# A change to a kernel

A Trainium2 kernel in raw Bass. Each change is traced through the code before it is run; then its result is given, and at the end why.

## The inputs

The reference program's inputs, by name, type and shape:

~~~text
L0_attn_x: float32 [8, 512, 256]
L0_attn_w_qkv: float32 [256, 768]
L0_attn_b_qkv: float32 [768]
L0_attn_w_out: float32 [256, 256]
L0_attn_b_out: float32 [256]
L0_ffn_wqkv: float32 [2, 256, 1536]
L0_ffn_q_scale: float32 [2, 64]
L0_ffn_k_scale: float32 [2, 64]
L0_ffn_wo: float32 [2, 512, 256]
L0_ffn_ln_g: float32 [2, 256]
L0_ffn_ln_b: float32 [2, 256]
L0_ffn_w1: float32 [2, 256, 1364]
L0_ffn_b1: float32 [2, 1364]
L0_ffn_w2: float32 [2, 682, 256]
L0_ffn_b2: float32 [2, 256]
~~~

## The kernel

This version passes the check below. Parts that the changes do not touch are left out, as marked.

~~~python
from contextlib import ExitStack
from dataclasses import dataclass
import numpy as np
import concourse.bass as bass
from concourse import mybir
F32 = mybir.dt.float32
F32R = mybir.dt.float32r
BF16 = mybir.dt.bfloat16
ALU = mybir.AluOpType
ACT = mybir.ActivationFunctionType
AX = mybir.AxisListType
P = 128
NEG = -1.0e30
MADE = 15
LN_EPS = 1e-5
NB, S, DM = 8, 512, 256
TB = S // P
KT = DM // P
AH, AD = 16, 16
HP = 4
AG = AH // HP
FH, FD = 8, 64
INNER = FH * FD
HID = 682
DEPTH = 2
def wait_apart(eng, K, sem, value):
    if not isinstance(value, int):
        value = eng.snap(eng.to_reg(value))
        eng.wait_ge(K["made"], MADE)
    eng.wait_ge(sem, value)
def constants(nc, ctx):
    sb = lambda name, shape, dt: ctx.enter_context(nc.sbuf_tensor(name, shape, dt))
    return {
        "half": sb("half", [P, TB], F32),
        "least": sb("least", [P, 2], F32),
        "ident": sb("ident", [P, P], F32),
        "identb": sb("identb", [P, P], BF16),
        "window": sb("window", [P, 2, P], BF16),
        "window_sw": sb("window_sw", [P, 2, P], BF16),
        "made": ctx.enter_context(nc.semaphore("const_made")),
    }
def make_constants(pool, k):
    made = k["made"]
    pool.memset(k["ident"][:, :], 0.0).then_inc(made, 1)
    pool.wait_ge(made, 1)
    pool.affine_select(out=k["ident"][:, :], in_=k["ident"][:, :], compare_op=ALU.not_equal, fill=1.0, base=0,
                       pattern=[[-1, P]], channel_multiplier=1).then_inc(made, 1)
    pool.memset(k["identb"][:, :], 0.0).then_inc(made, 1)
    pool.memset(k["window"][:, :, :], 0.0).then_inc(made, 1)
    pool.memset(k["window_sw"][:, :, :], 0.0).then_inc(made, 1)
    pool.wait_ge(made, 5)
    pool.affine_select(out=k["identb"][:, :], in_=k["identb"][:, :], compare_op=ALU.not_equal, fill=1.0, base=0,
                       pattern=[[-1, P]], channel_multiplier=1).then_inc(made, 1)
    for m, n, sign in ((k["window"], 1, -1), (k["window"], 0, 1)):
        pool.affine_select(out=m[:, n, :], in_=m[:, n, :], compare_op=ALU.is_ge, fill=NEG, base=0,
                           pattern=[[sign, P]], channel_multiplier=-sign).then_inc(made, 1)
    for at in (0, P // 2):
        pool.wait_ge(made, 8 + 4 * at // P)
        m = k["window_sw"][at:at + P // 2]
        pool.affine_select(out=m[:, 0, :], in_=m[:, 0, :], compare_op=ALU.is_ge, fill=NEG, base=at - P // 2,
                           pattern=[[1, P]], channel_multiplier=-1).then_inc(made, 1)
        pool.affine_select(out=m[:, 1, :], in_=m[:, 1, :], compare_op=ALU.is_ge, fill=NEG, base=P // 2 - at,
                           pattern=[[-1, P]], channel_multiplier=1).then_inc(made, 1)
    pool.wait_ge(made, 12)
    pool.memset(k["half"][:, :], -0.5).then_inc(made, 1)
    pool.memset(k["least"][:, 0:1], -1e-24).then_inc(made, 1)
    pool.memset(k["least"][:, 1:2], 1e-24).then_inc(made, 1)
    pool.wait_ge(made, MADE)
class Stage:
    def __init__(self, steps, ahead, opening, base, **engines):
        self.steps, self.ahead, self.opening, self.base, self.engines = steps, ahead, opening, base, engines
# ... lines 72 to 81 left out
def parse(text):
    return [(name, int(i)) for name, i in (s.rsplit(":", 1) for s in text.split())]
# ... lines 84 to 96 left out
class Banks:
    def __init__(self, nc, ctx):
        self.double = [ctx.enter_context(nc.psum_tensor(f"d{n}", [P, 2, S], F32)) for n in range(2)]
        self.single = [ctx.enter_context(nc.psum_tensor(f"b{n}", [P, S], F32)) for n in range(4)]
def shared(nc, ctx, prefix, table):
    def sem(name):
        if name not in table:
            table[name] = ctx.enter_context(nc.semaphore(prefix + name))
        return table[name]
    return sem
ROOM = 206400
PLACES = [
    dict(w=0, work=32768, xt=69632, Q=77888, K=98368, V=114752, rots=122944, xr=127040, negm=131136, mrow=135232,
         PT=140352, PS=156736, rr=162880, pick=166976, zt=172096, zh=180288, zl=188480, wo=196672),
    dict(w=131136, work=163968, xt=155712, Q=100416, K=0, V=16384, rots=200832, xr=94976, negm=40960, mrow=45056,
         PT=50688, PS=67072, rr=73216, pick=93696, zt=77312, zh=85504, zl=32768, wo=122944)]
class ZeroRows:
    def __init__(self, nc, ctx, rows):
        self.rows, self.tile = rows, ctx.enter_context(nc.sbuf_tensor("zero_row", [NB, DM // 4], F32))
        self.made, self.out = ctx.enter_context(nc.semaphore("zero_set")), ctx.enter_context(nc.semaphore("zero_out"))
    def set(self, dve):
        dve.memset(self.tile[:, :], 0.0).then_inc(self.made, 1)
    def store(self, sp):
        sp.wait_ge(self.made, 1)
        for a in self.rows:
            for c in range(0, DM, DM // 4):
                sp.dma_start(a[:, 0, c:c + DM // 4], self.tile[:, :]).then_inc(self.out, 16)
    def done(self, sp):
        sp.wait_ge(self.out, 64 * len(self.rows))
def first_attention(nc, ctx, K, at, banks, scr, w, xin, rows_out, zeros, ahead, x, w_qkv, b_qkv, w_out, b_out, dst):
    sb = lambda name, shape, dt=F32: ctx.enter_context(nc.sbuf_tensor("a_" + name, shape, dt))
    put = lambda offset, name, shape, dt=F32: at(offset, "a_" + name, shape, dt)
    sem = lambda name: ctx.enter_context(nc.semaphore("a_" + name))
# ... lines 130 to 136 left out
    ODD, SHIFT = 64, 63
    Q, Kk = put(77888, "Q", [P, AH // 2, S + P], F32R), put(98368, "K", [P, AH // 2, S], F32R)
    tri = put(205888, "tri", [P, 2, P], BF16)
    V = put(114752, "V", [P, TB, AH, 32])
    negm = sb("negm", [P, TB, AH])
    mrow = put(122944, "mrow", [HP, AG, S], F32R)
    QOFF = [0, 512, 896, 1152]
    PT = put(131136, "PT", [P, 2, HP, 1280])
# ... lines 145 to 148 left out
    NC = S // 32
    ot, on = put(196672, "ot", [P, NC, 32]), put(198720, "on", [P, NC, 32], F32R)
    zn, rc = put(200768, "zn", [P, NC, AD]), sb("rc", [P, NC])
    ztf = put(201792, "ztf", [P, S])
    zt = put(172096, "zt", [P, AG, S], F32R)
    xr = put(188480, "xr", [P, TB, DM])
    y, out = put(192576, "y", [P, TB, DM]), rows_out
    st, mv = sb("st", [P, TB, 6]), sb("mv", [P, TB, 2])
    ve, rs, nb, half = sb("ve", [P, TB]), sb("rs", [P, TB]), sb("nb", [P, TB]), K["half"]
    FB = banks.single[0:2]
    QK_IN = [FB[1], FB[0], FB[1], FB[0]]
    MT_IN = [FB[0], FB[0], FB[0], FB[1]]
    O_IN = [FB[0], FB[1], FB[1], FB[0]]
    V_IN = [FB[1], FB[1], FB[0], FB[1]]
    Y_IN = [FB[1], FB[0], FB[1], FB[0]]
    MX = banks.double
    SC = banks.single[2:4]
# ... lines 166 to 172 left out
    mx_full, max_done, sc_full, exp_done = sem("mx_full"), sem("max_done"), sem("sc_full"), sem("exp_done")
    y_full, y_done = sem("y_full"), sem("y_done")
    mt_full, mrow_done, masked = sem("mt_full"), sem("mrow_done"), sem("masked")
# ... lines 176 to 182 left out
    NF, NE = 10, 4
    PAIRS, PG = AH // 2, HP // 2
    MU, EU = PAIRS * TB, PAIRS * 3
    GM, GE = PG * TB, PG * 3
    STEPS = parse("""
# ... lines 188 to 195 left out
    FIRST = [s for s in STEPS if s[0][0] == "f"]
    OPENING = parse("""
# ... lines 198 to 202 left out
    def sync(sp):
        sp.dma_start(xin[:, :, :], x[0].rearrange("(t p) d -> p t d", p=P)).then_inc(x_in, 16)
        for k in range(KT):
            sp.dma_start(w_raw[:, k, :], w_qkv[P * k:P * k + P]).then_inc(w_loaded[k], 16)
        for n in range(2):
            sp.dma_start(bqk[:, n::2], b_qkv[DM * n:DM * n + DM].rearrange("(h p) -> p h", p=P),
                         allow_slow_non_contiguous=True).then_inc(b_loaded, 16)
        sp.dma_start(bv[:, :], b_qkv[2 * DM:].partition_broadcast(P)).then_inc(b_loaded, 16)
        sp.dma_start(bo[:, :], b_out.partition_broadcast(P)).then_inc(b_loaded, 16)
        wo_rows = w_out.rearrange("(g j d) n -> j d g n", j=HP, d=AD)
        for r in range(2 * HP):
            sp.dma_start(wo[AD * r:AD * r + AD, :, :], wo_rows[r // 2]).then_inc(wo_loaded, 16)
        def do(name, i, b):
            if name == "f_x":
                if not isinstance(b, int):
                    sp.wait_ge(front_full, (b - 1) * NF + 2)
                    sp.dma_start(xin[:, :, :], x[b].rearrange("(t p) d -> p t d", p=P)).then_inc(x_in, 16)
            elif name == "f_qe":
                sp.wait_ge(front_free, b * NE + 1 + i)
                rows = slice(P * i, P * i + P)
                for slot in (0, 2 if i % 2 else 1):
                    sp.dma_start(scr[b, rows, slot], qk_hi[:, i, :].bitcast(F32)).then_inc(parts_out[i // 2], 16)
                sp.wait_ge(lo_done, b * 4 + 1 + i)
                sp.dma_start(scr[b, rows, 1 if i % 2 else 2], qk_lo[:, i, :].bitcast(F32))                   .then_inc(parts_out[i // 2], 16)
            elif name == "f_load":
                wait_apart(sp, K, parts_out[i // 2], b * 96 + 96)
                if i == 0 and isinstance(b, int):
                    sp.wait_ge(stacks_set, 2)
                    sp.wait_ge(v_set, 5)
                if not isinstance(b, int):
                    sp.wait_ge(sc_full, 2 * ((b - 1) * EU + GE * (i + 1)))
                r0, t0 = ODD * (i % 2), 2 * (i // 2)
                for t, dst_t in ((t0, Q), (t0 + 1, Kk)):
                    first = P * t + r0
                    rows = scr[b, first:first + ODD].rearrange("(h e d) k n -> e (d k) h n", e=2, d=AD)
                    for hh in range(2):
                        at = ODD * hh
                        sp.dma_start(dst_t[at:at + 3 * AD, PG * i:PG * i + PG, 0:S].bitcast(F32), rows[hh])\
                            .then_inc(stacked[i], 16)
            elif name in ("mt", "f_mt"):
                sp.wait_ge(mrow_done, b * AG + i + 1)
                for p in range(PG):
                    sp.dma_start(Q[SHIFT:P:ODD, PG * i + p, 0:S].bitcast(F32),
                                 mrow[2 * p:2 * p + 2, i, :].bitcast(F32)).then_inc(m_in[i], 16)
            elif name == "nw":
                ahead.load(sp, ahead_raw)
                zeros.store(sp)
            elif name == "nx":
                sp.wait_ge(front_full, NB * NF)
                sp.wait_ge(stored, 16)
                ahead.first(sp)
            elif name == "nwo":
                sp.wait_ge(o_full, NB * AG)
                ahead.load_wo(sp)
            elif name == "end" and isinstance(b, int):
                sp.wait_ge(out_done, NB * TB)
                sp.dma_start(dst[NB - 1, 1:1 + S].rearrange("(t p) d -> p t d", p=P), out[:, :, :])\
                    .then_inc(ahead.last, 16)
                zeros.done(sp)
        return do
    def gpsimd(pool):
# ... lines 264 to 266 left out
        pool.affine_select(out=tri[:, 0, :], in_=tri[:, 0, :], compare_op=ALU.is_ge, fill=NEG, base=0,
                           pattern=[[1, P]], channel_multiplier=-1).then_inc(tri_set, 1)
        for n, at in enumerate((0, ODD)):
            half_rows = tri[at:at + ODD, 1, :]
            pool.wait_ge(tri_set, 2 + n)
            pool.affine_select(out=half_rows, in_=half_rows, compare_op=ALU.is_ge, fill=NEG, base=at - ODD,
                               pattern=[[1, P]], channel_multiplier=-1).then_inc(tri_set, 1)
        for n, at in enumerate((32, ODD + 32)):
            pool.memset(Kk[at:at + 32, :, :].bitcast(F32), 1.0).then_inc(stacks_set, 1)
            pool.wait_ge(stacks_set, n + 1)
        def do(name, i, b):
            if name == "xr":
                pool.wait_ge(y_done, b * TB)
                pool.dma_start(xr[:, :, :], x[b].rearrange("(t p) d -> p t d", p=P)).then_inc(xr_in, 16)
            elif name == "f_qe":
                pool.wait_ge(front_free, b * NE + 1 + i)
# ... lines 283 to 285 left out
            elif name in ("ms", "f_ms"):
                g, late = i // 2, i % 2
                wait_apart(pool, K, exp_done, 2 * (b * EU + GE * g + GE - 1 + late))
                for j in (2 * late, 2 * late + 1):
                    diag = PT[:, g % 2, :, QOFF[j]:QOFF[j] + P]
                    pool.affine_select(out=diag, in_=diag, compare_op=ALU.is_ge, fill=0.0, base=0,
                                       pattern=[[0, HP], [1, P]], channel_multiplier=-1).then_inc(masked, 1)
            elif name == "z1" and i < AG - 1:
                wait_apart(pool, K, norm, b * 8 + 2 * i + 2)
                pool.tensor_copy(on[:, :, 0:AD], zn[:, :, :]).then_inc(zn_split, 1)
                pool.wait_ge(zn_split, b * 8 + 2 * i + 1)
                pool.tensor_tensor(on[:, :, AD:2 * AD], zn[:, :, :], on[:, :, 0:AD], ALU.subtract)\
# ... lines 298 to 446 left out
    def tensor(pe):
        def split_mm(o, a_hi, a_lo, r_hi, r_lo, first, last):
            pe.matmul(o, a_hi, r_hi, start=first, stop=False)
            pe.matmul(o, a_lo, r_hi, start=False, stop=False)
            return pe.matmul(o, a_hi, r_lo, start=False, stop=last)
        def bank_wait(done, b, units, i, hh):
            if not (isinstance(b, int) and b == 0 and i == 0):
                pe.wait_ge(done, 2 * (b * units + i) + hh - 1)
        def do(name, i, b):
            if name == "f_x":
                pe.wait_ge(x_in, b * 16 + 16)
                for h in range(KT):
# ... lines 459 to 463 left out
                    if isinstance(b, int):
                        pe.wait_ge(K["made"], 2)
                    for t in range(TB):
                        m = pe.transpose(FB[h][:, P * t:P * t + P], xin[:, t, P * h:P * h + P],
# ... lines 468 to 505 left out
            elif name in ("sm", "f_sm"):
# ... lines 507 to 513 left out
                if i == 0:
                    pe.wait_ge(tri_set, 4)
                    pe.wait_ge(K["made"], MADE)
                for hh in range(2):
                    rows = slice(ODD * hh, ODD * hh + SHIFT)
# ... lines 519 to 550 left out
            elif name in ("st", "f_st"):
# ... lines 552 to 556 left out
                for hh in range(2):
                    rows = slice(ODD * hh, ODD * hh + ODD)
                    bank_wait(exp_done, b, EU, i, hh)
                    if t < 2:
                        m = pe.matmul(SC[hh][:, 0:S - P * t], Kk[rows, p, P * t:P * t + P], Q[rows, p, P * t:S],
                                      start=True, stop=True)
                    else:
                        for j in (2, 3):
                            at = 2 * P * (j - 2)
                            m = pe.matmul(SC[hh][:, at:at + 2 * P], Kk[rows, p, P * j:P * j + P],
                                          Q[rows, p, P * j:P * j + 2 * P], start=(j == 2), stop=True,
                                          skip_group_check=True)
                    m.then_inc(sc_full, 1)
            elif name == "pv":
                pe.wait_ge(masked, 4 * (b * AG + i + 1))
                if i == 0:
                    pe.wait_ge(mrow_done, b * AG + 3)
# ... lines 574 to 611 left out
class LocalWeights:
    def __init__(self, nc, ctx, lay, at, place, w, xin, x, wqkv, wo_w):
        sem = lambda name: ctx.enter_context(nc.semaphore(f"lw{lay}_" + name))
        self.nc, self.x, self.wqkv, self.wo_w, self.w = nc, x, wqkv, wo_w, w
        self.w_hi, self.w_lo = (t[:, :].rearrange("p (k n) -> p k n", k=KT) for t in w)
        self.wo_hi, self.wo_lo = (at(place["wo"] + 4096 * n, f"lw{lay}_wo{n}", [P, INNER // P, DM], F32R)
                                  for n in range(2))
        self.wo = at(place["rr"], f"lw{lay}_wo_raw", [P, INNER // P, DM], F32)
        self.xin = xin
        self.x_in, self.loaded, self.hi_done, self.lo_done = sem("x_in"), sem("loaded"), sem("hi_done"), sem("lo_done")
        self.wo_loaded = sem("wo_loaded")
        self.ready, self.last = sem("ready"), sem("last")
    def load(self, sp, raw):
        for k in range(KT):
            sp.dma_start(raw[k], self.wqkv[P * k:P * k + P]).then_inc(self.loaded, 16)
    def load_wo(self, sp):
        sp.dma_start(self.wo[:, :, :], self.wo_w.rearrange("(k p) n -> p k n", p=P)).then_inc(self.wo_loaded, 16)
    def first(self, sp):
        sp.dma_start(self.xin[:, :, :], self.x[0].rearrange("(t p) d -> p t d", p=P)).then_inc(self.x_in, 16)
    def high(self, act, raw, n):
        if n < KT:
            act.wait_ge(self.loaded, 16 * KT)
            self.nc.scalar.activation(self.w_hi[:, n, :], raw[n], ACT.Copy).then_inc(self.hi_done, 1)
        else:
            act.wait_ge(self.wo_loaded, 16)
            self.nc.scalar.activation(self.wo_hi[:, :, :], self.wo[:, :, :], ACT.Copy).then_inc(self.hi_done, 1)
    def low(self, dve, raw, n):
        dve.wait_ge(self.hi_done, n + 1)
        if n < KT:
            dve.tensor_tensor(self.w_lo[:, n, :], raw[n], self.w_hi[:, n, :], ALU.subtract).then_inc(self.lo_done, 1)
        else:
            dve.tensor_tensor(self.wo_lo[:, :, :], self.wo[:, :, :], self.wo_hi[:, :, :], ALU.subtract)\
                .then_inc(self.lo_done, 1)
def local_attention(nc, ctx, K, at, place, banks, sem, lay, before, own, ahead, rows_out, x, q_scale, k_scale, rot, dst):
    sb = lambda name, shape, dt=F32: ctx.enter_context(nc.sbuf_tensor(f"l{lay}_" + name, shape, dt))
# ... lines 647 to 655 left out
    QH, QL = (put("Q", f"Q{n}", [P, FH // 2, S + P], F32R, 10240 * n) for n in range(2))
    KH, KL = (put("K", f"K{n}", [P, FH // 2, S], F32R, 8192 * n) for n in range(2))
    LOW = 32
# ... lines 659 to 661 left out
    V = put("V", "V", [P, TB, INNER])
    ones = put("pick", "ones", [P, FD], off=1024)
    PT = put("PT", "PT", [P, 2, 2, TB, 2 * P])
    PS = put("PS", "PS", [P, 2, 2, TB - 1, P])
# ... lines 666 to 668 left out
    xr, out = put("xr", "xr", [P, TB, DM]), rows_out
    FB = [banks.double[0][:, n, :] for n in range(2)]
    MX = [banks.double[1][:, n, :] for n in range(2)]
    SC = banks.single[0:2]
    OB, SB = banks.single[2:4]
    YB = [OB, SB]
    base, end = lay * NB, lay * NB + NB
# ... lines 676 to 678 left out
    front_full, hi_done = sem("front_full"), sem("hi_done")
    front_free, v_done = sem("front_free"), sem("v_done")
    sq_done, ss_raw = sem("sq_done"), sem("ss_raw")
    log_done, inv_done = sem("log_done"), sem("inv_done")
    summed, rotated = sem("summed"), sem("rotated")
    mx_full, max_done, sc_full, exp_done = sem("mx_full"), sem("max_done"), sem("sc_full"), sem("exp_done")
    ps_done = sem("ps_done")
    mt_full, mrow_done = sem("mt_full"), sem("mrow_done")
    o_full, ln_done, rr_done, z_done = sem("o_full"), sem("ln_done"), sem("rr_done"), sem("z_done")
    zh_done, zl_done = sem("zh_done"), sem("zl_done")
    y_full, y_done = sem("y_full"), sem("y_done")
    xr_in, stored = sem("xr_in"), ahead.ready
    NF, QK_AT, T_AT, V_AT = 22, 2, 10, 18
    FREED = V_AT
    PAIRS, UNITS = FH // 2, FH // 2 * TB // 2
    STEPS = parse("""
        f_x:0 f_xe:0 sm:4 st:0 f_qk:0 f_qe:0 f_qe:1 f_qk:1 st:1 sm:5 ps:0 f_qk:2 f_iv:0 f_qe:2 ps:1 st:2
        f_qe:3 f_qk:3 st:3 sm:6 f_iv:1 f_qe:4 f_qk:4 f_qk:5 sm:7 f_qe:5 z:0 f_iv:2 zn:0 pv:0 sv:0 f_qk:6
        f_qe:6 mt:1 f_qe:7 f_qk:7 st:4 f_iv:3 pv:1 st:5 ps:2 z:1 sv:1 st:6 f_t:0 zn:1 pv:2 f_te:0 z:2 sv:2
        f_sm:0 f_te:1 f_t:1 zn:2 ps:3 st:7 f_sm:1 f_t:2 zs:0 pv:3 f_te:2 f_sm:2 zs:1 zs:2 f_te:3 f_t:3 sv:3
        f_sm:3 z:3 xr:0 f_v:0 zn:3 zs:3 f_v:1 f_mt:0 f_v:2 out:0 out:1 out:2 f_v:3 out:3""")
    FIRST = [s for s in STEPS if s[0][0] == "f"]
    def sync(sp):
        def do(name, i, b):
            if name == "rl":
                sp.dma_start(scales[:, 0, :], q_scale.partition_broadcast(P)).then_inc(rots_in, 16)
                sp.dma_start(scales[:, 1, :], k_scale.partition_broadcast(P)).then_inc(rots_in, 16)
                for signal, count in before.rots:
                    sp.wait_ge(signal, count)
                for w in range(2):
                    for c in range(2):
                        sp.dma_start(rots[:, w, c, :, :], rot[w, c].rearrange("(t p) d -> p t d", p=P))\
                            .then_inc(rots_in, 16)
            elif name == "f_x":
                if not isinstance(b, int):
                    sp.wait_ge(front_full, (b - 1) * NF + 2)
                    sp.wait_ge(own.ready, 16 * NB - 16)
                    sp.wait_ge(own.last, 16)
                    sp.dma_start(xin[:, :, :], x[b - base].rearrange("(t p) d -> p t d", p=P)).then_inc(x_in, 16)
            elif name == "xr":
                sp.wait_ge(y_done, b * TB)
                sp.wait_ge(own.ready, 16 * NB - 16)
                sp.wait_ge(own.last, 16)
                sp.dma_start(xr[:, :, :], x[b - base].rearrange("(t p) d -> p t d", p=P)).then_inc(xr_in, 16)
            elif name == "nw":
                sp.wait_ge(front_full, end * NF)
                ahead.load(sp)
            elif name == "nx":
                sp.wait_ge(front_full, end * NF)
                sp.wait_ge(stored, 16)
                ahead.load_h(sp, 0)
            elif name == "out" and i == TB - 1 and isinstance(b, int):
                sp.wait_ge(y_done, end * TB)
                sp.dma_start(dst[NB - 1, 1:1 + S].rearrange("(t p) d -> p t d", p=P), out[:, :, :])\
                    .then_inc(ahead.last, 16)
        return do
    def gpsimd(pool):
        def do(name, i, b):
# ... lines 737 to 755 left out
            elif name == "f_iv":
                n, par = b * TB + i, i % 2
                pool.wait_ge(inv_done, n + 1)
                for w in range(2):
                    pool.wait_ge(summed, 2 * n + w + 1)
                    pool.tensor_tensor(qk[:, i, w, :].rearrange("p (h d) -> p h d", d=FD),
                                       t1[:, par, w, :].rearrange("p (h d) -> p h d", d=FD),
                                       inv[:, par, FH * w:FH * w + FH].unsqueeze(2)
                                       .to_broadcast([P, FH, FD]), ALU.mult).then_inc(rotated, 1)
            elif name == "ps":
                pool.wait_ge(exp_done, 2 * (b * UNITS + 2 * i + 2))
                pool.wait_ge(o_full, b * PAIRS + max(i - 1, 0))
                pool.tensor_tensor(PS[:, i % 2], PT[:, i % 2, :, 1:TB, 0:P], PT[:, i % 2, :, 0:TB - 1, P:2 * P],
                                   ALU.add).then_inc(ps_done, 1)
            elif name == "zs":
                pool.wait_ge(zh_done, b * PAIRS + i + 1)
                pool.tensor_tensor(zl[:, i, :], zt[:, i, :], zh[:, i, :], ALU.subtract).then_inc(zl_done, 1)
            elif name == "out" and i == TB - 1 and not isinstance(b, int):
# ... lines 774 to 782 left out
    def scalar(act):
        def do(name, i, b):
# ... lines 785 to 825 left out
            elif name == "st":
                p, j = i // 2, 2 * (i % 2)
                if j == 0:
                    act.wait_ge(o_full, b * PAIRS + max(p - 1, 0))
                for hh in range(2):
                    act.wait_ge(sc_full, 2 * (b * UNITS + i) + hh + 1)
                    nq = 4 * P if j == 0 else 3 * P
                    nc.scalar.activation(PT[:, p % 2, hh, j:j + 2, :].rearrange("p j q -> p (j q)")[:, 0:nq],
                                         SC[hh][:, 0:nq], ACT.Exp, scale=8.0).then_inc(exp_done, 1)
            elif name == "zs":
                if i == 0:
                    act.wait_ge(y_full, b * TB)
                act.wait_ge(z_done, b * PAIRS + i + 1)
                nc.scalar.activation(zh[:, i, :], zt[:, i, :], ACT.Identity).then_inc(zh_done, 1)
            elif name == "z":
                act.wait_ge(o_full, b * PAIRS + i + 1)
                act.wait_ge(z_done, b * PAIRS + max(i - 1, 0))
                nc.scalar.activation(rr[:, i % 2, :], SB[:, :], ACT.Ln).then_inc(ln_done, 1)
                act.wait_ge(ln_done, b * PAIRS + i + 1)
                nc.scalar.activation(rr[:, i % 2, :], rr[:, i % 2, :], ACT.Exp, scale=-1.0).then_inc(rr_done, 1)
            elif name == "ns":
                ahead.high(act, i)
        return do
    def vector(dve):
        H2 = FD // 2
        def rotary_factors():
            dve.wait_ge(rots_in, 96 * lay + 96)
            for w in range(2):
                sc = scales[:, w:w + 1, :].to_broadcast([P, TB, FD])
                dve.tensor_tensor(rots[:, w, 0, :, :], rots[:, w, 0, :, :], sc, ALU.mult)\
                    .then_inc(rots_done, 1)
                dve.scalar_tensor_tensor(out=rots[:, w, 1, :, 0:H2], in0=rots[:, w, 1, :, 0:H2], scalar=-1.0,
                                         in1=sc[:, :, H2:FD], op0=ALU.mult, op1=ALU.mult)\
                    .then_inc(rots_done, 1)
                dve.tensor_tensor(rots[:, w, 1, :, H2:FD], rots[:, w, 1, :, H2:FD], sc[:, :, 0:H2],
                                  ALU.mult).then_inc(rots_done, 1)
            dve.wait_ge(rots_done, 6 * lay + 6)
        def do(name, i, b):
# ... lines 864 to 877 left out
            elif name == "f_qe":
                blk, w, par = i // 2, i % 2, i // 2 % 2
                if not (isinstance(b, int) and blk < 2):
                    dve.wait_ge(rotated, b * 8 + 2 * blk - 2)
                f = FB[w][:, :].rearrange("p (h d) -> p h d", d=FD)
                a = t1[:, par, w, :].rearrange("p (h d) -> p h d", d=FD)
# ... lines 884 to 899 left out
            elif name in ("sm", "f_sm"):
# ... lines 901 to 903 left out
                for hh in range(2):
                    wait_apart(dve, K, mx_full, 2 * (b * UNITS + i) + hh + 1)
                    for t in range(2):
                        mask = wide if q + t else K["window"][:, 1, :]
# ... lines 908 to 913 left out
            elif name == "zn":
                dve.wait_ge(rr_done, b * PAIRS + i + 1)
                if i == 0:
                    dve.wait_ge(y_full, b * TB)
                dve.tensor_tensor(zt[:, i, :], OB[:, :], rr[:, i % 2, :], ALU.mult).then_inc(z_done, 1)
            elif name == "out":
# ... lines 920 to 924 left out
                dve.wait_ge(y_full, b * TB + i + 1)
                dve.tensor_tensor(out[:, i, :], YB[i % 2][:, 0:DM], xr[:, i, :], ALU.add).then_inc(y_done, 1)
            elif name == "ns":
                ahead.low(dve, i)
        return do
    def tensor(pe):
        def split_mm(o, a_hi, a_lo, r_hi, r_lo, first, last):
            pe.matmul(o, a_hi, r_hi, start=first, stop=False)
            pe.matmul(o, a_lo, r_hi, start=False, stop=False)
            return pe.matmul(o, a_hi, r_lo, start=False, stop=last)
        def front_wait(b, n):
            if not (isinstance(b, int) and n < 2):
                pe.wait_ge(front_free, b * FREED + n - 1)
        def pass_wait(done, b, i):
            if isinstance(b, int) and b == 0 and i == 0:
                return
            pe.wait_ge(done, 2 * (b * UNITS + i))
        def do(name, i, b):
            if name == "banks":
# ... lines 944 to 1002 left out
            elif name in ("mt", "f_mt"):
                pe.wait_ge(max_done, 2 * (b * UNITS + 4 * i + 4))
                pe.wait_ge(ln_done, b * PAIRS + i)
                if name == "f_mt" and not isinstance(b, int):
                    pe.wait_ge(y_done, (b - 1) * TB)
# ... lines 1008 to 1012 left out
            elif name == "st":
# ... lines 1014 to 1017 left out
                if i % 4 == 0:
                    pe.wait_ge(mrow_done, b * 2 + i // 4 + 1)
                pass_wait(exp_done, b, i)
                for t in range(2):
                    j = 2 * u + t
                    key, qry = slice(P * j, P * j + P), slice(P * j, P * j + 2 * P)
                    for n, (kk, qq) in enumerate(((KH, QH), (KH, QL), (KL, QH), (pick, mrow))):
                        for hh in range(2):
                            rows = slice(FD * hh, FD * hh + FD)
                            if n < 3:
                                lhs, rhs = kk[rows, p, key], qq[rows, p, qry]
                            else:
                                lhs, rhs = kk[rows, p % 2, :], qq[rows, p // 2, qry]
                            pe.matmul(SC[hh][:, 2 * P * t:2 * P * t + 2 * P], lhs, rhs, start=(t == 0 and n == 0),
                                      stop=False, skip_group_check=True)
                for n, table in enumerate((K["window"], K["window_sw"])):
                    for blk in range(2):
                        for hh in range(2):
                            rows, at = slice(FD * hh, FD * hh + FD), FD * (hh ^ n)
                            m = pe.matmul(SC[hh][:, :].rearrange("p (t b q) -> p t b q", t=2, b=2)
                                          [:, :, blk, at:at + FD], table[rows, 1 - blk, :],
                                          K["identb"][rows, FD * hh:FD * hh + FD].unsqueeze(1)
                                          .to_broadcast([FD, 2, FD]), start=False, stop=True,
                                          skip_group_check=True)
                            if n == 1 and blk == 1:
                                m.then_inc(sc_full, 1)
            elif name == "pv":
                pe.wait_ge(exp_done, 2 * (b * UNITS + 2 * i + 2))
                pe.wait_ge(z_done, b * PAIRS + i)
                pe.wait_ge(y_done, b * TB)
                pe.wait_ge(v_done, b * TB + TB)
                for j in range(TB):
                    nq = P if j == TB - 1 else 2 * P
                    for hh in range(2):
# ... lines 1052 to 1055 left out
            elif name == "sv":
                pe.wait_ge(ps_done, b * PAIRS + i + 1)
                pe.wait_ge(ln_done, b * PAIRS + i)
                pe.wait_ge(mrow_done, b * 2 + (1 if i == 0 else 2))
                pe.wait_ge(y_done, b * TB)
# ... lines 1061 to 1069 left out
            elif name == "out":
                if i == 0:
                    pe.wait_ge(zl_done, b * PAIRS + PAIRS)
                    pe.wait_ge(own.lo_done, KT + 1)
                elif i == 1:
# ... lines 1075 to 1084 left out
    return Stage(STEPS, FIRST, FIRST, base, sync=sync, gpsimd=gpsimd, scalar=scalar, vector=vector, tensor=tensor), left
class FeedForwardWeights:
    def __init__(self, nc, ctx, lay, at, place, w, h, x, ln_g, ln_b, w1_w, b1_w, w2_w, b2_w):
        sem = lambda name: ctx.enter_context(nc.semaphore(f"mw{lay}_" + name))
        sb = lambda name, shape: ctx.enter_context(nc.sbuf_tensor(f"mw{lay}_" + name, shape, F32))
# ... lines 1090 to 1109 left out
    def load_h(self, sp, b):
        h, x = self.h, self.x
        sp.dma_start(h[:, :, 0:P], x[b, 1:1 + S, 0:P].rearrange("(t p) d -> p t d", p=P)).then_inc(self.h_in, 16)
        sp.dma_start(h[:, :, P:DM], x[b, 0:S, P:DM].rearrange("(t p) d -> p t d", p=P)).then_inc(self.h_in, 16)
    def load(self, sp):
# ... lines 1115 to 1120 left out
        for at in (0, AT):
            sp.dma_start(self.w2[at:at + TAIL, NF, :], self.w2_w[full:HID]).then_inc(self.w2_loaded, 16)
        sp.dma_start(self.w2[TAIL:TAIL + 1, NF, :], self.b2_w.unsqueeze(0)).then_inc(self.w2_loaded, 16)
        for table, vector in ((self.gam, self.ln_g), (self.bet, self.ln_b)):
            sp.dma_start(table[:, :], vector.rearrange("(k p) -> p k", p=P),
                         allow_slow_non_contiguous=True).then_inc(self.loaded, 16)
        for k in range(2):
            sp.dma_start(b1[:, k, 0:NF], self.b1_w[HID * k:HID * k + full].rearrange("(n p) -> p n", p=P),
                         allow_slow_non_contiguous=True).then_inc(self.loaded, 16)
            sp.dma_start(b1[AT * k:AT * k + TAIL, k, NF:NT], self.b1_w[HID * k + full:HID * k + HID].unsqueeze(1),
                         allow_slow_non_contiguous=True).then_inc(self.loaded, 16)
    def zero(self, pool):
        pool.memset(self.w2[:, self.NF, :], 0.0).then_inc(self.w2_zero, 1)
        pool.memset(self.mix_raw[:, :, :], 0.0).then_inc(self.mix_zero, 1)
    def mix(self, pool):
        NF, TAIL, AT, MIX = self.NF, self.TAIL, self.AT, self.MIX
        pool.wait_ge(self.w_loaded, 16)
        pool.wait_ge(self.mix_zero, 1)
        pool.tensor_copy(self.mix_raw[:, :, 0:TAIL], self.w_raw[:, :, P * NF:HID]).then_inc(self.mix_set, 1)
        pool.tensor_copy(self.mix_raw[:, :, AT:MIX], self.w_raw[:, :, HID + P * NF:2 * HID]).then_inc(self.mix_set, 1)
    def high(self, act, n):
        copy = self.nc.scalar.activation
        if n < KT:
            act.wait_ge(self.w_loaded, 16)
            copy(self.w_hi[:, n, :], self.w_raw[:, n, :], ACT.Copy).then_inc(self.hi_done, 1)
        else:
            act.wait_ge(self.mix_set, 2)
            copy(self.mix_hi[:, :, :], self.mix_raw[:, :, :], ACT.Copy).then_inc(self.hi_done, 1)
            act.wait_ge(self.w2_loaded, 64)
            NF, MIX = self.NF, self.MIX
            copy(self.w2_hi[:, 0:NF, :], self.w2[:, 0:NF, :], ACT.Copy).then_inc(self.hi_done, 1)
            copy(self.w2_hi[0:MIX, NF, :], self.w2[0:MIX, NF, :], ACT.Copy).then_inc(self.hi_done, 1)
    def low(self, dve, n):
# ... lines 1154 to 1157 left out
        else:
# ... lines 1159 to 1162 left out
            NF, MIX = self.NF, self.MIX
# ... lines 1164 to 1167 left out
def feed_forward(nc, ctx, K, at, place, raw_at, banks, sem, lay, before, own, ahead, rows_out, x, residual, dst):
    sb = lambda name, shape, dt=F32: ctx.enter_context(nc.sbuf_tensor(f"m{lay}_" + name, shape, dt))
    put = lambda spot, off, name, shape, dt=F32: at(place[spot] + off, f"m{lay}_" + name, shape, dt)
    last = residual is not None
    base, end = lay * NB, lay * NB + NB
    NF, TAIL, AT, MIX, NT = own.NF, own.TAIL, own.AT, own.MIX, own.NT
# ... lines 1174 to 1178 left out
    st, mv = sb("st", [P, TB, 6]), sb("mv", [P, TB, 2])
# ... lines 1180 to 1184 left out
    xr = put("work", 4096, "xr", [P, TB, DM])
# ... lines 1186 to 1189 left out
    FB = [banks.double[0][:, n, :] for n in range(2)]
    AB = [[banks.double[1][:, n, :] for n in range(2)], banks.single[0:2]]
    WB = [b[:, :].rearrange("p (t d) -> p t d", t=2) for b in banks.single[2:4]]
# ... lines 1193 to 1205 left out
    STEPS = parse("""
        f_n:0 w1:2 h:2 f_m:0 w2:0 w1:3 w2:1 w1:4 h:3 h:4 f_in:0 xr:0 f_t:0 w1:5 w2:2 h:5 w2:3 w2:4 f_te:0 w2:5
        y:0 f_w1:0 f_h:0 f_w1:1 fin:0 f_h:1""")
    FIRST = [s for s in STEPS if s[0] in ("f_n", "f_m", "f_in", "f_t", "f_te", "f_w1", "f_h")]
    def sync(sp):
        def do(name, i, b):
            if name == "f_in":
                sp.wait_ge(normed, b * TB)
                sp.wait_ge(own.ready, 16 * NB - 16)
                sp.wait_ge(own.last, 16)
                own.load_h(sp, b - base)
            elif name == "banks":
                sp.wait_ge(own.lo_done, KT + 3)
            elif name == "xr":
                sp.wait_ge(y_done, b * TB)
                sp.wait_ge(own.ready, 16 * NB - 16)
                sp.wait_ge(own.last, 16)
                sp.dma_start(xr[:, :, :], x[b - base, 1:1 + S].rearrange("(t p) d -> p t d", p=P))\
                    .then_inc(xr_in, 16)
                if last:
                    sp.dma_start(res[:, :, :], residual[b - base, 1:1 + S]
                                 .rearrange("(t p) d -> p t d", p=P)).then_inc(res_in, 16)
            elif name == "nw":
                sp.wait_ge(*before.sums)
                ahead.load(sp, [ahead_raw[:, k, :] for k in range(KT)])
            elif name == "nx":
                sp.wait_ge(normed, end * TB)
                sp.wait_ge(stored, 16)
                ahead.first(sp)
            elif name == "nwo":
                sp.wait_ge(w2_done, end * NT)
                ahead.load_wo(sp)
            elif name == "fin" and isinstance(b, int):
                if last:
                    sp.wait_ge(out_done, NB * TB)
                else:
                    sp.wait_ge(y_done, end * TB)
                sp.dma_start(dst[NB - 1].rearrange("(t p) d -> p t d", p=P), out[:, :, :])\
                    .then_inc(last_stored, 16)
                if last:
                    sp.wait_ge(last_stored, 16)
        return do
    def gpsimd(pool):
        def do(name, i, b):
# ... lines 1250 to 1264 left out
            elif name == "xr" and last:
                pool.wait_ge(xr_in, b * 16 + 16)
                pool.wait_ge(res_in, (b - base) * 16 + 16)
                pool.tensor_tensor(xr[:, :, :], xr[:, :, :], res[:, :, :], ALU.add).then_inc(res_done, 1)
            elif name == "y" and last:
                wait_apart(pool, K, var2_done, b - base + 1)
# ... lines 1271 to 1327 left out
    def vector(dve):
        def do(name, i, b):
            if name == "f_n":
# ... lines 1331 to 1333 left out
                for t in range(TB):
                    dve.bn_stats(st[:, t, :], h[:, t, :]).then_inc(stats, 1)
                for t in range(TB):
                    wait_apart(dve, K, stats, b * TB + t + 1)
# ... lines 1338 to 1396 left out
        def split_mm(o, a_hi, a_lo, r_hi, r_lo, first, last):
            pe.matmul(o, a_hi, r_hi, start=first, stop=False)
            pe.matmul(o, a_lo, r_hi, start=False, stop=False)
            return pe.matmul(o, a_hi, r_lo, start=False, stop=last)
# ... lines 1401 to 1465 left out
    return Stage(STEPS, FIRST, (), base, sync=sync, gpsimd=gpsimd, scalar=scalar, vector=vector, tensor=tensor), left
def rotary():
    half = np.arange(0, FD, 2, dtype=np.float32)
    inv_freq = (np.float32(1.0) / np.float32(10000.0) ** (half / np.float32(FD))).astype(np.float32)
    t = np.arange(S, dtype=np.float32)
    freqs = t[:, None] * inv_freq[None, :]
    freqs = np.concatenate([freqs, freqs], -1)
    base = (half + np.float32(0.4 * FD)) / np.float32(1.4 * FD)
    power = (t - np.float32(S // 2)) / np.float32(P // 2)
    scale = base[None, :].astype(np.float64) ** power[:, None].astype(np.float64)
    scale = np.concatenate([scale, scale], -1)
    cos, sin = np.cos(freqs.astype(np.float64)), np.sin(freqs.astype(np.float64))
    return np.stack([np.stack([cos * scale, sin * scale]), np.stack([cos / scale, sin / scale])]).astype(np.float32)
JOINS = [
# ... lines 1480 to 1482 left out
        st:17 st:18 +f_qe:0 +f_qk:0 ms:5 st:19 z3:0 +f_qk:1 +f_qe:1 st:20 +f_iv:0 ms:6 +f_qe:2 ms:7 +f_qk:2
        z2:1 st:21 +f_qe:3 +f_qk:3 st:22 pv:2 z0:2 z1:2 +f_iv:1 st:23 +f_qe:4 +f_qk:4 +f_qe:5 z0:3 +f_qk:5
        z3:1 z2:2 +f_iv:2 pv:3 +f_qk:6 z1:3 +f_qk:7 +f_qe:6 z3:2 z2:3 +f_qe:7 out:0 +set:0 out:1 z3:3 out:2
        +f_iv:3 +f_te:0 +f_t:0 out:3 +f_te:1 +f_t:1 +f_sm:0 +f_t:2 +f_te:2 +f_sm:1 +pick:0 +f_t:3 end:0 nwo:0
        +f_te:3 +f_sm:2 +f_v:0 +f_v:1 +f_v:2 +f_sm:3 ns:2 +f_v:3 +banks:0 +f_mt:0"""),
    parse("""
        sm:4 ps:0 nz:0 nx:0 st:0 xr:0 sm:5 +f_n:0 st:1 ps:1 sm:6 st:2 sm:7 ns:0 pv:0 z:0 sv:0 st:3 nw:0 zn:0
        mt:1 st:4 pv:1 zs:0 ns:1 st:5 nm:0 z:1 sv:1 ps:2 +f_m:0 ps:3 st:6 zs:1 zn:1 pv:2 z:2 sv:2 zn:2 st:7
        +f_t:0 zs:2 +f_te:0 pv:3 z:3 zs:3 sv:3 zn:3 +f_w1:0 +set:0 out:0 out:1 out:2 out:3 ns:2 +f_h:0
        +banks:0 +nw:0 +f_w1:1 +f_h:1"""),
    parse("""
        +rot:0 ns:0 +rl:0 +edge:0 w1:2 nx:0 ns:1 h:2 w1:3 +f_xe:0 h:3 +f_x:0 w1:4 w1:5 +f_qk:0 +f_qk:1 h:4
        +f_qe:0 +tab:0 xr:0 +f_qe:1 +f_iv:0 +f_qe:2 +f_qe:3 fin:0 w2:0 +f_iv:1 +f_qe:4 +f_qe:5 +f_qk:2 +f_qk:3
        w2:1 +f_qk:4 +f_qk:5 +f_qk:6 +f_qk:7 +f_iv:2 +f_qe:6 w2:2 w2:3 +f_qe:7 h:5 w2:4 w2:5 +f_iv:3 +f_t:0
        +f_t:1 +set:0 +f_te:0 y:0 +f_sm:0 +f_te:1 +f_sm:1 +f_t:2 nwo:0 +f_te:2 +f_sm:2 +f_te:3 +pick:0
        +banks:0 +f_t:3 +f_sm:3 +f_v:0 +f_v:1 ns:2 +f_v:2 +f_v:3 +f_mt:0"""),
    parse("""
        nx:0 sm:4 st:0 +f_n:0 st:1 sm:5 nz:0 ns:0 ps:0 pv:0 sm:6 st:2 sv:0 sm:7 z:0 ps:1 st:3 ps:2 mt:1 zs:0
        +f_m:0 ps:3 pv:1 st:4 nm:0 st:5 zn:0 z:1 sv:1 st:6 pv:2 zn:1 zs:1 ns:1 sv:2 z:2 st:7 zn:2 +f_t:0 nw:0
        zs:2 +f_te:0 pv:3 sv:3 xr:0 z:3 zs:3 zn:3 +f_w1:0 out:0 out:1 out:2 out:3 +set:0 ns:2 +banks:0 +f_h:0
        +f_w1:1 +f_h:1"""),
    parse("""w1:2 h:2 w2:0 w1:3 w2:1 w1:4 h:3 h:4 xr:0 w1:5 w2:2 h:5 w2:3 w2:4 w2:5 y:0 fin:0"""),
]
NAMES = ["L0_attn_x", "L0_attn_w_qkv", "L0_attn_b_qkv", "L0_attn_w_out", "L0_attn_b_out", "L0_ffn_wqkv",
         "L0_ffn_q_scale", "L0_ffn_k_scale", "L0_ffn_wo", "L0_ffn_ln_g", "L0_ffn_ln_b", "L0_ffn_w1", "L0_ffn_b1",
         "L0_ffn_w2", "L0_ffn_b2", "rot"]
def program(nc, t, out):
    dram = lambda name, shape: nc.dram_tensor(name, shape, F32, kind="Internal").ap()
# ... lines 1511 to 1514 left out
    with ExitStack() as ctx:
        K = constants(nc, ctx)
# ... lines 1517 to 1519 left out
        ctx.enter_context(nc.sbuf_tensor("room", [P, ROOM // 4], F32))
        at = lambda offset, name, shape, dt: nc.alloc_sbuf_tensor_at(name, shape, dt, offset=start + offset)
# ... lines 1522 to 1547 left out
            def _(sp):
                follow(sp, "sync", stages, JOINS)
            @block.gpsimd
            def _(pool):
                follow(pool, "gpsimd", stages, JOINS)
            @block.scalar
            def _(act):
                follow(act, "scalar", stages, JOINS)
            @block.vector
            def _(dve):
                follow(dve, "vector", stages, JOINS)
            @block.tensor
            def _(pe):
                follow(pe, "tensor", stages, JOINS)
def kernel(**inputs):
    import concourse.bacc as bacc
    from concourse.bass_utils import run_bass_kernel_spmd
    nc = bacc.Bacc("TRN2", target_bir_lowering=False, num_devices=1)
    arrays = {f"in_{n}": np.ascontiguousarray(rotary() if n == "rot" else inputs[n]) for n in NAMES}
    t = {n: nc.dram_tensor(f"in_{n}", arrays[f"in_{n}"].shape, F32, kind="ExternalInput").ap() for n in NAMES}
    out = nc.dram_tensor("out", [NB, S, DM], F32, kind="ExternalOutput").ap()
    program(nc, t, out)
    return run_bass_kernel_spmd(nc, [arrays], core_ids=[0]).results[0]["out"]
~~~

## The check

Each version is built for the chip and then run in the instruction-level simulator with its race detector on. The run must end, and the outputs must be finite and agree with the reference within bounds. A version can fail by a data race, a semaphore race, a deadlock, NaN or inf, wrong values, a read of memory that it has not written, or a refusal by the build. The simulator fills memory that was never written with NaN and refuses most reads of bytes that still belong to an earlier tile.

## Change 1, to the kernel above

~~~diff
--- before.py
+++ after.py
@@ -11,7 +11,7 @@
 AX = mybir.AxisListType
 P = 128
 NEG = -1.0e30
-MADE = 15
+MADE = 10
 LN_EPS = 1e-5
 NB, S, DM = 8, 512, 256
 TB = S // P
@@ -36,7 +36,6 @@
         "ident": sb("ident", [P, P], F32),
         "identb": sb("identb", [P, P], BF16),
         "window": sb("window", [P, 2, P], BF16),
-        "window_sw": sb("window_sw", [P, 2, P], BF16),
         "made": ctx.enter_context(nc.semaphore("const_made")),
     }
 def make_constants(pool, k):
@@ -47,21 +46,12 @@
                        pattern=[[-1, P]], channel_multiplier=1).then_inc(made, 1)
     pool.memset(k["identb"][:, :], 0.0).then_inc(made, 1)
     pool.memset(k["window"][:, :, :], 0.0).then_inc(made, 1)
-    pool.memset(k["window_sw"][:, :, :], 0.0).then_inc(made, 1)
-    pool.wait_ge(made, 5)
+    pool.wait_ge(made, 4)
     pool.affine_select(out=k["identb"][:, :], in_=k["identb"][:, :], compare_op=ALU.not_equal, fill=1.0, base=0,
                        pattern=[[-1, P]], channel_multiplier=1).then_inc(made, 1)
     for m, n, sign in ((k["window"], 1, -1), (k["window"], 0, 1)):
         pool.affine_select(out=m[:, n, :], in_=m[:, n, :], compare_op=ALU.is_ge, fill=NEG, base=0,
                            pattern=[[sign, P]], channel_multiplier=-sign).then_inc(made, 1)
-    for at in (0, P // 2):
-        pool.wait_ge(made, 8 + 4 * at // P)
-        m = k["window_sw"][at:at + P // 2]
-        pool.affine_select(out=m[:, 0, :], in_=m[:, 0, :], compare_op=ALU.is_ge, fill=NEG, base=at - P // 2,
-                           pattern=[[1, P]], channel_multiplier=-1).then_inc(made, 1)
-        pool.affine_select(out=m[:, 1, :], in_=m[:, 1, :], compare_op=ALU.is_ge, fill=NEG, base=P // 2 - at,
-                           pattern=[[-1, P]], channel_multiplier=1).then_inc(made, 1)
-    pool.wait_ge(made, 12)
     pool.memset(k["half"][:, :], -0.5).then_inc(made, 1)
     pool.memset(k["least"][:, 0:1], -1e-24).then_inc(made, 1)
     pool.memset(k["least"][:, 1:2], 1e-24).then_inc(made, 1)
@@ -682,7 +672,7 @@
     log_done, inv_done = sem("log_done"), sem("inv_done")
     summed, rotated = sem("summed"), sem("rotated")
     mx_full, max_done, sc_full, exp_done = sem("mx_full"), sem("max_done"), sem("sc_full"), sem("exp_done")
-    ps_done = sem("ps_done")
+    ps_done, masked = sem("ps_done"), sem("masked")
     mt_full, mrow_done = sem("mt_full"), sem("mrow_done")
     o_full, ln_done, rr_done, z_done = sem("o_full"), sem("ln_done"), sem("rr_done"), sem("z_done")
     zh_done, zl_done = sem("zh_done"), sem("zl_done")
@@ -692,10 +682,10 @@
     FREED = V_AT
     PAIRS, UNITS = FH // 2, FH // 2 * TB // 2
     STEPS = parse("""
-        f_x:0 f_xe:0 sm:4 st:0 f_qk:0 f_qe:0 f_qe:1 f_qk:1 st:1 sm:5 ps:0 f_qk:2 f_iv:0 f_qe:2 ps:1 st:2
+        f_x:0 f_xe:0 sm:4 st:0 f_qk:0 f_qe:0 f_qe:1 f_qk:1 st:1 sm:5 ms:0 ps:0 f_qk:2 f_iv:0 f_qe:2 ms:1 ps:1 st:2
         f_qe:3 f_qk:3 st:3 sm:6 f_iv:1 f_qe:4 f_qk:4 f_qk:5 sm:7 f_qe:5 z:0 f_iv:2 zn:0 pv:0 sv:0 f_qk:6
-        f_qe:6 mt:1 f_qe:7 f_qk:7 st:4 f_iv:3 pv:1 st:5 ps:2 z:1 sv:1 st:6 f_t:0 zn:1 pv:2 f_te:0 z:2 sv:2
-        f_sm:0 f_te:1 f_t:1 zn:2 ps:3 st:7 f_sm:1 f_t:2 zs:0 pv:3 f_te:2 f_sm:2 zs:1 zs:2 f_te:3 f_t:3 sv:3
+        f_qe:6 mt:1 f_qe:7 f_qk:7 st:4 f_iv:3 pv:1 st:5 ms:2 ps:2 z:1 sv:1 st:6 f_t:0 zn:1 pv:2 f_te:0 z:2 sv:2
+        f_sm:0 f_te:1 f_t:1 zn:2 ms:3 ps:3 st:7 f_sm:1 f_t:2 zs:0 pv:3 f_te:2 f_sm:2 zs:1 zs:2 f_te:3 f_t:3 sv:3
         f_sm:3 z:3 xr:0 f_v:0 zn:3 zs:3 f_v:1 f_mt:0 f_v:2 out:0 out:1 out:2 f_v:3 out:3""")
     FIRST = [s for s in STEPS if s[0][0] == "f"]
     def sync(sp):
@@ -762,8 +752,16 @@
                                        t1[:, par, w, :].rearrange("p (h d) -> p h d", d=FD),
                                        inv[:, par, FH * w:FH * w + FH].unsqueeze(2)
                                        .to_broadcast([P, FH, FD]), ALU.mult).then_inc(rotated, 1)
+            elif name == "ms":
+                pool.wait_ge(exp_done, 2 * (b * UNITS + 2 * i + 2))
+                for hh in range(2):
+                    diag, past = PT[:, i % 2, hh, :, 0:P], PT[:, i % 2, hh, 0:TB - 1, P:2 * P]
+                    pool.affine_select(out=diag, in_=diag, compare_op=ALU.is_ge, fill=0.0, base=0,
+                                       pattern=[[0, TB], [1, P]], channel_multiplier=-1).then_inc(masked, 1)
+                    pool.affine_select(out=past, in_=past, compare_op=ALU.is_ge, fill=0.0, base=0,
+                                       pattern=[[0, TB - 1], [-1, P]], channel_multiplier=1).then_inc(masked, 1)
             elif name == "ps":
-                pool.wait_ge(exp_done, 2 * (b * UNITS + 2 * i + 2))
+                pool.wait_ge(masked, 4 * (b * PAIRS + i + 1))
                 pool.wait_ge(o_full, b * PAIRS + max(i - 1, 0))
                 pool.tensor_tensor(PS[:, i % 2], PT[:, i % 2, :, 1:TB, 0:P], PT[:, i % 2, :, 0:TB - 1, P:2 * P],
                                    ALU.add).then_inc(ps_done, 1)
@@ -1028,21 +1026,12 @@
                                 lhs, rhs = kk[rows, p, key], qq[rows, p, qry]
                             else:
                                 lhs, rhs = kk[rows, p % 2, :], qq[rows, p // 2, qry]
-                            pe.matmul(SC[hh][:, 2 * P * t:2 * P * t + 2 * P], lhs, rhs, start=(t == 0 and n == 0),
-                                      stop=False, skip_group_check=True)
-                for n, table in enumerate((K["window"], K["window_sw"])):
-                    for blk in range(2):
-                        for hh in range(2):
-                            rows, at = slice(FD * hh, FD * hh + FD), FD * (hh ^ n)
-                            m = pe.matmul(SC[hh][:, :].rearrange("p (t b q) -> p t b q", t=2, b=2)
-                                          [:, :, blk, at:at + FD], table[rows, 1 - blk, :],
-                                          K["identb"][rows, FD * hh:FD * hh + FD].unsqueeze(1)
-                                          .to_broadcast([FD, 2, FD]), start=False, stop=True,
-                                          skip_group_check=True)
-                            if n == 1 and blk == 1:
+                            m = pe.matmul(SC[hh][:, 2 * P * t:2 * P * t + 2 * P], lhs, rhs, start=(t == 0 and n == 0),
+                                          stop=(n == 3), skip_group_check=True)
+                            if t == 1 and n == 3:
                                 m.then_inc(sc_full, 1)
             elif name == "pv":
-                pe.wait_ge(exp_done, 2 * (b * UNITS + 2 * i + 2))
+                pe.wait_ge(masked, 4 * (b * PAIRS + i + 1))
                 pe.wait_ge(z_done, b * PAIRS + i)
                 pe.wait_ge(y_done, b * TB)
                 pe.wait_ge(v_done, b * TB + TB)
@@ -1486,8 +1475,8 @@
         +f_iv:3 +f_te:0 +f_t:0 out:3 +f_te:1 +f_t:1 +f_sm:0 +f_t:2 +f_te:2 +f_sm:1 +pick:0 +f_t:3 end:0 nwo:0
         +f_te:3 +f_sm:2 +f_v:0 +f_v:1 +f_v:2 +f_sm:3 ns:2 +f_v:3 +banks:0 +f_mt:0"""),
     parse("""
-        sm:4 ps:0 nz:0 nx:0 st:0 xr:0 sm:5 +f_n:0 st:1 ps:1 sm:6 st:2 sm:7 ns:0 pv:0 z:0 sv:0 st:3 nw:0 zn:0
-        mt:1 st:4 pv:1 zs:0 ns:1 st:5 nm:0 z:1 sv:1 ps:2 +f_m:0 ps:3 st:6 zs:1 zn:1 pv:2 z:2 sv:2 zn:2 st:7
+        sm:4 ms:0 ps:0 nz:0 nx:0 st:0 xr:0 sm:5 +f_n:0 st:1 ms:1 ps:1 sm:6 st:2 sm:7 ns:0 pv:0 z:0 sv:0 st:3 nw:0 zn:0
+        mt:1 st:4 pv:1 zs:0 ns:1 st:5 nm:0 z:1 sv:1 ms:2 ps:2 +f_m:0 ms:3 ps:3 st:6 zs:1 zn:1 pv:2 z:2 sv:2 zn:2 st:7
         +f_t:0 zs:2 +f_te:0 pv:3 z:3 zs:3 sv:3 zn:3 +f_w1:0 +set:0 out:0 out:1 out:2 out:3 ns:2 +f_h:0
         +banks:0 +nw:0 +f_w1:1 +f_h:1"""),
     parse("""
@@ -1497,8 +1486,8 @@
         +f_t:1 +set:0 +f_te:0 y:0 +f_sm:0 +f_te:1 +f_sm:1 +f_t:2 nwo:0 +f_te:2 +f_sm:2 +f_te:3 +pick:0
         +banks:0 +f_t:3 +f_sm:3 +f_v:0 +f_v:1 ns:2 +f_v:2 +f_v:3 +f_mt:0"""),
     parse("""
-        nx:0 sm:4 st:0 +f_n:0 st:1 sm:5 nz:0 ns:0 ps:0 pv:0 sm:6 st:2 sv:0 sm:7 z:0 ps:1 st:3 ps:2 mt:1 zs:0
-        +f_m:0 ps:3 pv:1 st:4 nm:0 st:5 zn:0 z:1 sv:1 st:6 pv:2 zn:1 zs:1 ns:1 sv:2 z:2 st:7 zn:2 +f_t:0 nw:0
+        nx:0 sm:4 st:0 +f_n:0 st:1 sm:5 nz:0 ns:0 ms:0 ps:0 pv:0 sm:6 st:2 sv:0 sm:7 z:0 ms:1 ps:1 st:3 ms:2 ps:2 mt:1 zs:0
+        +f_m:0 ms:3 ps:3 pv:1 st:4 nm:0 st:5 zn:0 z:1 sv:1 st:6 pv:2 zn:1 zs:1 ns:1 sv:2 z:2 st:7 zn:2 +f_t:0 nw:0
         zs:2 +f_te:0 pv:3 sv:3 xr:0 z:3 zs:3 zn:3 +f_w1:0 out:0 out:1 out:2 out:3 +set:0 ns:2 +banks:0 +f_h:0
         +f_w1:1 +f_h:1"""),
     parse("""w1:2 h:2 w2:0 w1:3 w2:1 w1:4 h:3 h:4 xr:0 w1:5 w2:2 h:5 w2:3 w2:4 w2:5 y:0 fin:0"""),
~~~

### Trace

1. The diff in order.
 - `MADE` goes from 15 to 10.
 - `window_sw` (512 bytes per partition) goes, with its memset, its four `affine_select`s and the waits on 5, 8, 10 and 12. A wait on 4 appears.
 - `masked` is added to the local attention's semaphores.
 - Steps `ms:0..3` are added to the local `STEPS`, `JOINS[1]` and `JOINS[3]`, each directly before `ps` of the same index.
 - Pool gains an `ms` branch that writes PT in place.
 - `ps` and `pv` wait on `masked` instead of `exp_done`.
 - `st` on the tensor engine drops the mask matmuls. `stop` and the `sc_full` increment move to n == 3.

2. Constants. The increments are: ident memset 1, ident select 2, identb memset 3, window memset 4, `wait_ge(made, 4)`, identb select 5, window selects 6 and 7, half 8, least 9 and 10. `MADE = 10` is exact. The waits lost with the removed block were on 5, 8, 10 and 12. The 5 becomes 4 because one memset left. The rest stood there only for `window_sw` and its selects; without them every operand here starts at partition 0, and the three final memsets touch half and least, which nothing earlier writes. The tensor engine's literal 2 still means the ident select. Printed uses of the table include `K["window"]`, `K["half"]` and `K["identb"]`, all kept. Some users of `made` may sit in lines left out; nothing is assumed of them.

3. Are the new masks the old ones? The old block added `table[rows, 1 - blk, :]` transposed by an identity, so out[k, q] took table[q, 1-blk, k].
 - blk 0 used window[:, 1], built with `pattern=[[-1, P]]`, multiplier +1: keep where q - k >= 0. New `diag` has pattern [1, P] and multiplier -1, which is q - k >= 0.
 - blk 1 used window[:, 0], pattern +1, multiplier -1: keep where k - q >= 0. New `past` has pattern [-1, P] and multiplier +1, the same.
 
 The boundaries q = k agree in both. The zero steps [0, TB] and [0, TB - 1] repeat the mask per key block, which is right since each block has its own local origin.

4. Does `ms` read bytes that exp did not write? For j = 0, exp writes nq = 512, blocks 0 and 1 whole. For j = 2, nq = 384, block 2 whole and block 3 columns 0:128. `diag` covers blocks 0..3 columns 0:128; `past` covers blocks 0..2 columns 128:256. The unwritten quarter, block 3 columns 128:256, is in neither. Operands are fp32 SBUF of shapes [128, 4, 128] and [128, 3, 128], matching their patterns. GpSimd touches no PSUM here.

5. Score bank. The loop is t 0..1, n 0..3, hh 0..1. `start` is true only at t = 0, n = 0, once per bank SC[hh], and clears the bits of the whole 2 KiB bank. At t = 1, n = 0 columns 256:512 have clear bits and are overwritten; the Trainium skill's PSUM page states this for a matmul without the first flag. n = 1..3 then add. Each bank still sees one row tile (rows FD*hh), so no row-tile conflict is introduced.
 Increments are at t = 1, n = 3: hh 0 then hh 1, two per unit. ScalarE waits `2 * (b * UNITS + i) + hh + 1`: for b = 0, i = 0 these are 1 and 2; for b = 15, i = 7 they are 255 and 256. The first increment belongs to the last write of SC[0], and matmuls complete in program order. `pass_wait` still holds the next unit back.

6. Semaphore `masked`. `ms` adds 4 per pair. For b = 0, i = 0 the waits ask 4; b = 3, i = 2 asks 4*15 = 60; the last, b = 15, i = 3, asks 256. Layer 1 starts at b = 8 with 128 already counted, since all four `ms` steps occur in the body list and in both join lists. First attention's semaphore of that name has the `a_` prefix. Only GpSimd increments it, and each wait asks for every increment so far issued up to that pair, so no other set can meet it.

7. Hazards on PT.
 - Exp to `ms`: `wait_ge(exp_done, 2 * (b * UNITS + 2 * i + 2))`; i = 0, b = 0 asks 4, units 0 and 1, both heads. i = 3 asks 16. Covered.
 - `ms` to `ps` on the same engine: the wait on `masked` orders them across cores as well.
 - `ms` to `pv`: the `masked` wait, which also carries exp's completion, so the dropped `exp_done` wait is implied.
 - `sv` waits `ps_done`, which follows `masked`, so a direct PT read there is ordered also.
 - Next exp into slot p % 2 waits `o_full >= b * 4 + p - 1`; pair p - 2's `pv`, behind its `ms`, precedes that count. For p = 0 and 1 the count is b * 4, all of the preceding item. Where `o_full` is incremented is left out, but z reads the SB bank after it.
 
 The four selects of one `ms` write disjoint ranges.

8. Can the new edge `ms:i` to `pv:i` close a cycle? On GpSimd `ms:i` waits what `ps:i` used to wait first, at the same place, so GpSimd itself stalls no earlier. What can be new is the tensor engine stopping at `pv:i` rather than `sv:i`.
 - Body: `ms:1` needs units 2 and 3, both before `pv:1`. Ahead of `ms:2` stand `ps:1` (needs o_full b*4) and f_iv:3, whose f_qk:7 comes before st:4. Ahead of `ms:3` stands `ps:2`, needing o_full b*4+1, that is pair 0; zs:0 comes later. st:7 precedes pv:3.
 - `JOINS[1]`: the tensor order st:2 pv:0 sv:0 st:3 meets GpSimd order ms:0 ps:0 ms:1. pv:0 needs ms:0 (units 0, 1); nothing there needs unit 3. ms:3 awaits unit 7, issued after sv:2, which needs ps:2, already ahead of ms:3. nm:0 stands before ms:2 and waits on loads gated by `front_full`, not on pv:2.
 - `JOINS[3]`: ms:2 is far ahead of st:5, but pv:1 needs only ms:1 and sv:1 only ps:1, both earlier in GpSimd order. zs:0 ahead of ms:3 needs zn:0, which needs z:0 and sv:0. st:6, pv:2 and sv:2 precede st:7; none needs ms:3.
 
 Any GpSimd part of `f_m` would be in lines left out; its list position precedes pv:3. No cycle is found.

9. Can exp overflow now that masked scores enter it unmasked? The row maximum is still taken over allowed keys, so a future key may exceed it. The argument is 8 * (s - m), with q and k normalised. `rotary` scales by base^((i-j)/64), base at least 0.4/1.4 = 0.286; for i - j = -127 the factor reaches about 12 in the smallest-base dimensions. The extreme, fully aligned case is about 8*12 = 96 plus a few, above fp32's 88.7. That needs q and k concentrated in those few of 64 dimensions. For spread vectors the mean squared factor is near 20, so s has deviation near sqrt(20/64) = 0.56; five deviations give 2.8 and an argument near 26, finite. The past side's masked distances 129..255 shrink instead. The select then replaces these values by 0 rather than multiplying, so nothing leaks into pv or the sums.

10. Step 5's move leaves columns 384:512 of unit j = 3 unmasked, but exp reads 384 columns there, so they stay unused.

11. Space shrinks by 512 bytes per partition. One semaphore is added; the total cannot be formed from the printed lines.

12. Forecast: no certain fault appears. The riskiest access is the in-place select on PT, closed by `pool.wait_ge(exp_done, ...)` before it and `pe.wait_ge(masked, 4 * (b * PAIRS + i + 1))` after it. The remaining risks are exp overflow on unusual inputs and unseen users of `made`. A pass is expected.

Verdict before the run: it passes the check (chance of passing: 87 in 100).

### Result

The version produced NaN or inf.

~~~text
NonfiniteError: dt.float32@b0_set:[[512, 128], [1, 384]]_acted has 1 nonfinite elements, 0.002034505208333333%
~~~

## Trying a fix

Step 9 weighed this overflow but dismissed it. The message names `b0`, `banks.single[0]`, which is `SC[0]` here. 384 columns is `3 * P`, the exp of an odd `st` unit, and 1 of 128 * 384 is the printed percentage. The diff took the mask matmuls out of `st`, so a masked score above the row's allowed maximum reaches `ACT.Exp, scale=8.0` unmasked; future keys grow by up to about 12, and one argument most likely passed 88.7. `ms` zeroes it only after the exp has written it. A repair must bound the exp's argument and leave allowed scores, which may exceed the rounded maximum slightly, as they are. Capping on ScalarE keeps the change's masking and needs no new step: Relu of 8 - 8s, then Exp of 8 minus that.

~~~diff
--- before.py
+++ after.py
@@ -12,5 +12,5 @@
 P = 128
 NEG = -1.0e30
-MADE = 10
+MADE = 11
 LN_EPS = 1e-5
 NB, S, DM = 8, 512, 256
@@ -34,4 +34,5 @@
         "half": sb("half", [P, TB], F32),
         "least": sb("least", [P, 2], F32),
+        "cap": sb("cap", [P, 1], F32),
         "ident": sb("ident", [P, P], F32),
         "identb": sb("identb", [P, P], BF16),
@@ -56,4 +57,5 @@
     pool.memset(k["least"][:, 0:1], -1e-24).then_inc(made, 1)
     pool.memset(k["least"][:, 1:2], 1e-24).then_inc(made, 1)
+    pool.memset(k["cap"][:, :], 8.0).then_inc(made, 1)
     pool.wait_ge(made, MADE)
 class Stage:
@@ -673,5 +675,5 @@
     summed, rotated = sem("summed"), sem("rotated")
     mx_full, max_done, sc_full, exp_done = sem("mx_full"), sem("max_done"), sem("sc_full"), sem("exp_done")
-    ps_done, masked = sem("ps_done"), sem("masked")
+    ps_done, masked, capped = sem("ps_done"), sem("masked"), sem("capped")
     mt_full, mrow_done = sem("mt_full"), sem("mrow_done")
     o_full, ln_done, rr_done, z_done = sem("o_full"), sem("ln_done"), sem("rr_done"), sem("z_done")
@@ -829,6 +831,11 @@
                     act.wait_ge(sc_full, 2 * (b * UNITS + i) + hh + 1)
                     nq = 4 * P if j == 0 else 3 * P
-                    nc.scalar.activation(PT[:, p % 2, hh, j:j + 2, :].rearrange("p j q -> p (j q)")[:, 0:nq],
-                                         SC[hh][:, 0:nq], ACT.Exp, scale=8.0).then_inc(exp_done, 1)
+                    part = PT[:, p % 2, hh, j:j + 2, :].rearrange("p j q -> p (j q)")[:, 0:nq]
+                    if i == 0 and hh == 0:
+                        act.wait_ge(K["made"], MADE)
+                    nc.scalar.activation(part, SC[hh][:, 0:nq], ACT.Relu, bias=K["cap"][:, :], scale=-8.0)\
+                        .then_inc(capped, 1)
+                    act.wait_ge(capped, 2 * (b * UNITS + i) + hh + 1)
+                    nc.scalar.activation(part, part, ACT.Exp, bias=K["cap"][:, :], scale=-1.0).then_inc(exp_done, 1)
             elif name == "zs":
                 if i == 0:
~~~

The Exp argument becomes min(8, 8s), so no output exceeds e^8, while allowed scores keep their values up to fp32 rounding near 8. `capped` rises once per head and unit, and its wait orders the in-place Exp behind Relu. `made` now ends at 11, equal to `MADE`. The column costs less than `window_sw` freed. Remaining risks are one more semaphore, a likely small rounding difference, and any fault the inf hid. Chance of passing: 82 in 100.

The patched version passed the check.

The run confirms that bounding the Exp argument cures the fault; the patched version was not run on a chip. The `masked` order and the dropped mask matmuls stay. The patch adds a second ScalarE pass and a wait on `capped` for every head and unit. That allowed scores exceed the maximum only "slightly" rests on left-out lines. The hunks were tested only together.

## Why change 1 failed

The rule: where a masked score can lie far enough above the subtracted maximum to overflow Exp, mask before Exp, or bound the argument. It comes from the code and arithmetic. Before the change, the mask matmuls added `NEG` to forbidden scores while they were still in the bank, so Exp gave zero there however large the score was.

On a chip (not run), the `diag` select would put 0 over the value before `ps` and `pv` read it. The printed lines do not settle how ScalarE or that select treats the overflow, so harm is unclear.

The trace in hindsight. Step 9 went wrong. It found the mechanism and even a figure past the limit, "about 8*12 = 96 plus a few, above fp32's 88.7", then set it aside because "five deviations give 2.8 and an argument near 26, finite". That assumed independent, evenly spread q and k entries, which nothing printed supports. It also ignored a printed fact. `rotary_factors` multiplies `rots` by `scales`, loaded from `q_scale` and `k_scale`, so unit length alone need not bound the score; the lines that apply `rots` to q and k are left out. The step did write the argument as 8 * (s - m), but it allowed only a few for an allowed-key maximum m that may itself be negative, and it gave no bound on m.

Its closing remark that the select leaves nothing to leak does not help, because the check objects at the activation, before the select.

Step 12 listed "exp overflow on unusual inputs" as a leftover risk, while calling a PT access the riskiest. The kept positions in step 3 and the counts in steps 2, 4, 5 and 6 hold.

To carry over. When a mask moves from before Exp to after it, bound the masked scores against the maximum actually subtracted, with position factors and input scales included, or cap the argument of Exp. If the printed worst case passes 88.7 for fp32, a typical-case estimate does not close the question.
